# A change to a kernel

A Trainium2 kernel in raw Bass. Each change is traced through the code before it is run; then its result is given, and at the end why.

## The inputs

The reference program's inputs, by name, type and shape:

~~~text
x: float32 [16, 512, 256]
adj: int32 [16, 512, 512]
L0_gnn_Wq: float32 [256, 256]
L0_gnn_Wk: float32 [256, 256]
L0_gnn_Wv: float32 [256, 256]
L0_gnn_Wg: float32 [256, 512]
L0_gnn_bg: float32 [256]
L0_ffn_router_w: float32 [256, 8]
L0_ffn_Wg: float32 [8, 256, 512]
L0_ffn_Wu: float32 [8, 256, 512]
L0_ffn_Wd: float32 [8, 512, 256]
L0_ffn_Sg: float32 [256, 512]
L0_ffn_Su: float32 [256, 512]
L0_ffn_Sd: float32 [512, 256]
~~~

## The kernel

This version passes the check below. Parts that the changes do not touch are left out, as marked.

~~~python
from collections import namedtuple
from contextlib import ExitStack
import concourse.bass as bass
from concourse import mybir
P = 128
F32 = mybir.dt.float32
F32R = mybir.dt.float32r
BF16 = mybir.dt.bfloat16
I32 = mybir.dt.int32
U32 = mybir.dt.uint32
U16 = mybir.dt.uint16
ALU = mybir.AluOpType
ACT = mybir.ActivationFunctionType
AX_X = mybir.AxisListType.X
LN_EPS = 1e-5
MASKED = -1e30
BLOCK = 512
XW = 256 + 8
UNIT_AT = {"L0": 0, "M0": 1, "Q1": 2, "K1": 4, "V0": 6, "V1": 8, "C0": 10, "C1": 11, "R0": 12, "Z0": 14, "Z1": 15, "Z2": 16,
           "Z3": 17, "P0": 18, "P1": 19, "Q0": 22, "K0": 24, "X0": 29, "X1": 30}
HALVES = "QKV"
ACT_AT = {"exp": 5}
TURNED_BY_VECTOR = (14, 22)
DVE_AT = {"choose": 3, "mark": 4, "weigh": 6, "place": 14, "stat": 12, "var": 12, "bias0": 4, "bias1": 16, "gate": (17, 19),
          "x1": (18, 20), "stat2": (19, 21), "var2": 23}
POOL_AT = {"diff": 8, "x1": 10, "rstd": 12, "xn": 13, "rstd2": 24, "xn2": 25}
SCATTER_AT = {16 + j: j for j in range(8)}
SEAM_BANKS = {"L0": 5, "M0": 5, "C0": 4, "C1": 5, "R0": 4, "Z0": 5, "Z1": 4, "Z2": 5, "Z3": 4, "X0": 5, "X1": 4}
LAST_BANKS = {"L0": 5, "M0": 4, "R0": 5}
SEAM_HEAD = 4
SEAM_BEHIND = {"M0": "L0", "C1": "M0", "R0": "C0", "Z0": "C1", "Z1": "R0", "Z2": "Z0", "Z3": "Z1", "X0": "Z2", "X1": "Z3"}
LAST_BEHIND = {"L0": "X0", "M0": "X1", "R0": "L0"}
SEAM_RANKS = 14
SHARED_ORDER = (1, 0, 2)
SHARED_HIGH = {11: 1, 15: 0, 17: 2}
SHARED_LOW = {12: (1, 0), 13: (1, 1), 16: (0, 0), 17: (0, 1), 22: (2, 0), 24: (2, 1)}
FIRST_HIGH, FIRST_LOW = 24, 26
COUNT, SPLIT, TABLES, HALF_TABLES = 7, 8, 9, 10
Attention = namedtuple("Attention", "sync tensor scalar vector pool unit RT s_done t_free t_full pv s_rt g_full g_free "
                                    "s_st s_ref s_xnst")
Experts = namedtuple("Experts", "sync tensor scalar vector pool count")
def seam(nb, slots, count, slot, step, prepare=None):
    for b in range(-1, nb):
        for p in range(slots):
            slot(b, p)
            if prepare is not None and b == nb - 1:
                prepare(p)
    for p in range(SEAM_HEAD):
        slot(nb, p)
    groups = [[(nb, p), (nb, p + 1)] for p in range(SEAM_HEAD, slots, 2)] + [[(nb + 1, 0)]]
    groups += [[(nb + 1, p), (nb + 1, p + 1)] for p in range(1, slots - 1, 2)]
    for n in range(count):
        for q in range(4):
            step(n, q)
            if 4 * n + q < len(groups):
                for b, p in groups[4 * n + q]:
                    slot(b, p)
def attention_phase(nc, sems, held, banks, x, adj, wqkv, wgate, bg, router_w, xn_dram, x1_dram, xt2_dram, xg_dram,
                    ident, msum, xn2, xs, idx, s_scat, region):
    NB, N, D = x.shape
    NT = N // P
    NH = 8
    DK = D // NH
    KF = D // P
    HPT = P // DK
    SCALE = float(DK) ** -0.5
    E = router_w.shape[1]
    TURN = 3
    EXP = 1
    EVAC = 4
    PV = 12
    BACK = 21
    RING = 8
    GRP = 4
    TB_ = 2 * GRP
    HALF = 2 * P
    POS = NH * NT
    if True:
        def sb(name, shape, dt=F32):
            return held.enter_context(nc.sbuf_tensor(name, shape, dt))
        def sem(name):
            return sems.enter_context(nc.semaphore(name))
        S = banks[0:2]
        T = banks[2:4]
        C = banks[4]
        G = banks[5:8]
        QH, QL, KH, KL = range(4)
        SR = 3 * DK
# ... lines 89 to 194 left out
        RT_MAX = NT
        RT_IX = RT_MAX + NT
        RT_EF = RT_IX + 1
        RT_OH = RT_EF + 1
        RT_MB = RT_OH + 1
        RT_DL = RT_MB + 1
        RT_MSD = RT_DL + 1
        RT_EA = RT_MSD + 1
        RT_W0 = RT_EA + 1
        RT_W1 = RT_W0 + 3
        RT_MS = RT_W1 + 1
        RT_PICK = RT_MS + 1
        RT_SLOT = RT_PICK + 1
        RT_IDX = RT_SLOT + 1
        RT = RT_IDX
# ... lines 210 to 213 left out
        UNITS = {p: name for name, p in sorted(UNIT_AT.items(), key=lambda x: x[1])}
        ORDER = list(UNITS.values())
        NU = len(ORDER)
        HI = [u for u in ORDER if u[0] in "PQKC"]
        EARLY = [u for u in ORDER if UNIT_AT[u] < UNIT_AT["C0"]]
        PIECES = {p: [] for p in range(POS)}
        END_AT = {}
        for u in ORDER:
            n_pieces = 2 if u[0] in HALVES else 1
            for piece in range(n_pieces):
                PIECES[UNIT_AT[u] + piece].append((u, piece, piece == n_pieces - 1))
            END_AT[u] = UNIT_AT[u] + n_pieces - 1
        DONE = {p: [u for u in ORDER if END_AT[u] == p] for p in range(POS)}
        def has(b, name, att, pre, post):
            kind = name[0]
            return (late(b) if kind in "RLM" else att if kind == "V" or name in ("Q1", "K1") else
                    post if kind in "CZX" else pre)
        def late(b):
            return b >= 2 if isinstance(b, int) else True
        def unit(b, name):
            return (b + 1) * NU + ORDER.index(name)
        def bank(b, name):
            if b >= NB:
                return banks[(SEAM_BANKS if b == NB else LAST_BANKS)[name]]
            return G[unit(b, name) % 3]
        def hi_index(b, name):
            return (b + 1) * len(HI) + HI.index(name)
        def flags(b):
            return (b + 1) % 2, 0 <= b < NB, b < NB - 1, 1 <= b <= NB
        def behind(b, p, lag, att):
            if p >= lag:
                return b, p - lag, att
            before = att if not isinstance(b, int) else 0 < b <= NB
            return b - 1, p - lag + POS, before
        def copied(n, by_vector):
            whole, rest = n // POS, n % POS
            v = whole * len(TURNED_BY_VECTOR) + sum(p < rest for p in TURNED_BY_VECTOR)
            return v if by_vector else n - v
        def tile_of(p):
            return p // 16, p // 8 % 2, p % GRP, 2 * (p // 8 % 2) + p % 8 // GRP
        def pieces(b, p):
            if b == 0:
                return [u for u in PIECES[p] if u[0] not in EARLY]
            if b == NB and p == UNIT_AT["R0"]:
                return [u for u in PIECES[p] if u[0] != "R0"]
            if b == NB and p == SEAM_RANKS:
                return [("R0", 0, True)] + PIECES[p]
            return PIECES[p]
        def done(b, p):
            return [u for u in DONE.get(p, []) if b != 0 or u not in EARLY]
        def first(b):
            return isinstance(b, int) and b == -1
        def send_head(eng, r, part=range(3)):
            m, j = r // HPT, r % HPT
            for rows in part:
                a, c = [(QH, KH), (QL, KH), (QH, KL)][rows]
                eng.dma_start(f32(stack[DK * rows:DK * rows + DK, r, :, :]),
                              f32(qk[DK * j:DK * j + DK, m, a:c + 1:c - a, :])).then_inc(s_ref[r], 16)
        def sync(sp):
# ... lines 273 to 280 left out
            def refs(batch, unit_done, heads):
                for r in heads:
                    sp.wait_ge(g_free, unit_done)
                    send_head(sp, r)
            def begin(b):
                par, att, pre, post = flags(b)
                B = b + 1
                A = b - 1
# ... lines 289 to 311 left out
                if att:
                    sp.wait_ge(s_full, b * POS)
                    sp.nop().then_inc(s_held_sp, 1)
                    refs(b, unit(b, "K1") + 1, range(GRP, NH))
            def end(b):
                par, att, pre, post = flags(b)
                B = b + 1
                A = b - 1
# ... lines 320 to 354 left out
        def tensor(pe):
            pe.wait_ge(s_const, 9)
            def split(out, lh, ll, rh, rl, first, last):
                pe.matmul(out, lh, rh, start=first, stop=False)
                pe.matmul(out, lh, rl, start=False, stop=False)
                return pe.matmul(out, ll, rh, start=False, stop=last)
            def turn(out, src, kf):
                for i in range(NT):
                    last = pe.transpose(out[:, P * i:P * i + P], src[:, i, P * kf:P * kf + P], ident[:, :])
                return last
            def do_unit(b, par, name, piece, end):
                B, A = b + 1, b - 1
# ... lines 367 to 369 left out
                if piece == 0 and not (isinstance(b, int) and b == -1 and ORDER.index(name) < 2):
                    if b == NB + 1 and name != "R0":
                        pe.wait_ge(g_free, unit(NB, LAST_BEHIND[name]) + 1)
                    elif b == NB + 1:
                        pe.wait_ge(g_free, unit(b, LAST_BEHIND[name]) + 1)
                    elif b == NB and name in SEAM_BEHIND:
                        pe.wait_ge(g_free, unit(b, SEAM_BEHIND[name]) + 1)
                    elif b < NB:
                        pe.wait_ge(g_free, unit(b, name) - 2)
                    elif name == "L0":
                        pe.wait_ge(g_free, unit(b, name) - 1)
                if name[0] == "P":
# ... lines 382 to 423 left out
                elif name[0] == "M":
                    pe.wait_ge(g_free, unit(b, "L0") + 1)
                    last = pe.transpose(o[:, 0:P], lgt[:, :], ident[:, :])
                elif name[0] == "R":
# ... lines 428 to 437 left out
            def at(b, p):
# ... lines 439 to 476 left out
                if was and ep % TB_ == 0:
                    g, r = ep // 16, ep // TB_ % 2
                    if ep == 0:
                        pe.wait_ge(g_free, unit(eb, "V1") + 1)
                    if r == 0 and not (isinstance(eb, int) and eb == 0 and g == 0):
                        pe.wait_ge(s_norm, eb * 2 + g)
                    pe.wait_ge(t_free, copied(eb * POS + ep + TB_, False))
                    if any(ep <= q < ep + TB_ for q in TURNED_BY_VECTOR):
                        pe.wait_ge(t_freev, copied(eb * POS + ep + TB_, True))
                    for kt in range(NT):
                        for j in range(GRP):
                            last = pe.matmul(C[DK * j:DK * j + DK, HALF * r:HALF * r + HALF],
                                             v[:, kt, GRP * g + j, :], pt[r][:, j, kt, :],
                                             start=kt == 0, stop=kt == NT - 1)
                    last.then_inc(pv, 1)
                eb, ep, was = behind(b, p, BACK + 1, att)
                if was and ep % 16 == 0:
                    g = ep // 16
                    pe.wait_ge(s_ct, eb * 2 + g + 1)
                    for i in range(NT):
                        last = pe.transpose(C[:, P * i:P * i + P], ct[g][:, P * i:P * i + P], ident[:, :])
                    last.then_inc(b_full, 1)
            return at
        def scalar(act):
            zf = z[:, :, :].rearrange("p i d -> p (i d)")
            df = diff[:, :, :].rearrange("p i d -> p (i d)")
            def evacuate(b, par, name):
                B, A = b + 1, b - 1
                o = bank(b, name)
                k = int(name[1])
                act.wait_ge(g_full, unit(b, name) + 1)
                if name[0] in "ZLM":
                    act.wait_ge(g_free, unit(b, name))
                if name[0] == "P":
                    act.activation(xt_h[par][:, k, :], o[:, :], ACT.Copy).then_inc(g_hi, 1)
                elif name[0] in "QK":
                    if name[0] == "Q":
                        for h in range(GRP * k, GRP * k + GRP):
                            act.wait_ge(s_ref[h], (B - k) * 48)
                    act.activation(qk[:, k, QH if name[0] == "Q" else KH, :], o[:, :], ACT.Copy).then_inc(g_hi, 1)
                elif name[0] == "Z":
                    act.wait_ge(s_st, A * 32)
                    act.activation(z[:, k, :], o[:, 0:D], ACT.Tanh, scale=0.5).then_inc(g_free, 1)
                elif name[0] == "C":
                    act.activation(ct_h[:, k, :], o[:, :], ACT.Copy).then_inc(g_hi, 1)
                elif name[0] == "L":
                    act.wait_ge(g_full, unit(b - 1, "M0") + 1)
                    act.activation(lgt[:, :], o[:, 0:P], ACT.Copy).then_inc(g_free, 1)
                elif name[0] == "M":
                    act.wait_ge(s_rt, (b - 2) * RT)
                    act.activation(lg[:, :, :], o[:, 0:P].rearrange("p (i c) -> p i c", c=DK)[:, :, 0:E],
                                   ACT.Copy).then_inc(g_free, 1)
            def pass_by(b, name):
                act.wait_ge(g_full, unit(b, name) + 1)
                if name in HI:
                    act.wait_ge(g_hi, hi_index(b, name))
                else:
                    act.wait_ge(g_free, unit(b, name))
                act.nop().then_inc(g_hi if name in HI else g_free, 1)
            def second_choice(A):
                act.wait_ge(s_rt, A * RT + RT_DL)
                act.activation(el[:, :], dl[:, :], ACT.Exp).then_inc(s_el, 1)
            def at(b, p):
                par, att, pre, post = flags(b)
                A = b - 1
                if first(b) and p == UNIT_AT["P0"] + 1:
                    act.wait_ge(s_w, 80)
                    act.activation(wqkv_h[:, 0, :], zf[:, 0:3 * D], ACT.Copy).then_inc(s_set, 1)
                    act.activation(wqkv_h[:, 1, :], df[:, 0:3 * D], ACT.Copy).then_inc(s_set, 1)
                if first(b) and p == UNIT_AT["P1"] + 2:
                    act.activation(wg_h[:, :, :], x1[:, :, :], ACT.Copy).then_inc(s_set, 1)
                for name in ["L0"] if b > NB and p == 0 else [] if b > NB and p == 1 else done(b, p - 1):
                    if name[0] in "RVX":
                        pass
                    elif has(b, name, att, pre, post):
                        evacuate(b, par, name)
                    else:
                        pass_by(b, name)
                eb, ep, was = behind(b, p, EVAC, att)
                if was and ep not in TURNED_BY_VECTOR:
                    n = eb * POS + ep
                    act.wait_ge(t_full, n + 1)
                    if ep % TB_ == 0 and (not isinstance(eb, int) or eb > 0 or ep >= 16):
                        act.wait_ge(pv, eb * 4 + ep // TB_ - 1)
                    g, r, j, tq = tile_of(ep)
                    act.activation(pt[r][:, j, :, P * (tq % 2):P * (tq % 2) + P],
                                   T[ep % 2][:, :].rearrange("p (k q) -> p k q", q=P),
                                   ACT.Copy).then_inc(t_free, 1)
                eb, ep, was = behind(b, p, EXP, att)
                if was:
                    n = eb * POS + ep
                    i = ep % RING
                    g, r, j, tq = tile_of(ep)
                    if ep % 16 == 0 and (not isinstance(eb, int) or eb > 0):
                        act.wait_ge(s_norm, eb * 2 + g - 1)
                    act.wait_ge(s_done, n + 1)
                    act.activation(pf[i][:, :], pf[i][:, :], ACT.Exp, bias=nmax[:, i:i + 1], scale=-1.0,
                                   accum_out=den[:, g, tq, j:j + 1]).then_inc(p_exp, 1)
                eb, ep, was = behind(b, p, BACK, att)
                if was and ep % 16 == 0:
                    g = ep // 16
                    act.wait_ge(pv, eb * 4 + 2 * g + 2)
                    if not (isinstance(eb, int) and eb == 0):
                        act.wait_ge(b_full, eb * 2 + g - 1)
                    act.activation(ct[g][:, :], C[:, :], ACT.Copy).then_inc(s_ct, 1)
                if p == ACT_AT["exp"] and late(b):
                    second_choice(b - 2)
                if first(b) and p == POS - 1:
                    par0, att0, pre0, post0 = flags(0)
                    for name in EARLY:
                        if has(0, name, att0, pre0, post0):
                            if name[0] != "V":
                                evacuate(0, par0, name)
                        else:
                            pass_by(0, name)
            return at
        def vector(dve):
            zf = z[:, :, :].rearrange("p i d -> p (i d)")
            df = diff[:, :, :].rearrange("p i d -> p (i d)")
            dve.memset(f32(pick2[:, :]), 0.0).then_inc(s_pick, 1)
            dve.wait_ge(s_pick, 1)
            dve.memset(f32(pick2[0:2, :]), 1.0).then_inc(s_set, 1)
            dve.memset(rw_wide[:, :, :], 0.0).then_inc(s_pick, 1)
            def split_qkv(k):
                dve.wait_ge(s_set, 2 + k)
                dve.tensor_tensor(wqkv_l[:, k, :], (df if k else zf)[:, 0:3 * D], f32(wqkv_h[:, k, :]),
                                  ALU.subtract).then_inc(s_lo, 1)
            def prepare():
                dve.memset(msum[:, :], 0.0).then_inc(s_rt0, 1)
                dve.wait_ge(s_const, 9)
                dve.tensor_scalar(xs_meta[:, :, 3], tok_i[:, :], -float(N), None, ALU.add).then_inc(s_rt0, 1)
                dve.tensor_copy(iota_e[:, :], iota_i[:, :]).then_inc(s_rt0, 1)
                dve.wait_ge(s_rt0, 3)
                dve.tensor_scalar(start_e[:, :], iota_e[:, :], float(region), None, ALU.mult).then_inc(s_rt0, 1)
                dve.tensor_copy(bgh[:, :], bgt[:, :]).then_inc(s_set, 1)
                dve.wait_ge(s_pick, 2)
# ... lines 613 to 622 left out
            def scores_mask(b, par, k):
                B = b + 1
                dve.wait_ge(s_adj, B * 32 + 16 * k + 16)
                if not isinstance(b, int) or b >= 1:
                    dve.wait_ge(s_done, b * POS)
                dve.tensor_scalar(bias_q[par][:, 2 * k:2 * k + 2, :], adj_i[:, :, :], 0.0, MASKED,
                                  ALU.is_equal, ALU.mult).then_inc(s_bias, 1)
            def first_batch():
                dve.wait_ge(s_x, 16)
                statistics(xn, stats, s_stat, 0, range(NT))
                variance(stats, mv, vr, s_stat, 0)
                dve.wait_ge(s_rstd, 1)
                for i in range(NT):
                    dve.tensor_scalar(xn[:, i, :], xn[:, i, :], mv[:, i, 0:1], rstd[:, i:i + 1],
                                      ALU.subtract, ALU.mult).then_inc(s_xn, 1)
            def low(b, par, name):
                B, A = b + 1, b - 1
                o = bank(b, name)
                k = int(name[1])
                if name[0] in "PQKC":
                    dve.wait_ge(g_hi, hi_index(b, name) + 1)
                else:
                    dve.wait_ge(g_full, unit(b, name) + 1)
                dve.wait_ge(g_free, unit(b, name))
                if name[0] == "P":
                    dve.tensor_tensor(xt_l[par][:, k, :], o[:, :], f32(xt_h[par][:, k, :]), ALU.subtract).then_inc(g_free, 1)
                elif name[0] in "QK":
                    hi, lo = (QH, QL) if name[0] == "Q" else (KH, KL)
                    dve.tensor_tensor(qk[:, k, lo, :], o[:, :], f32(qk[:, k, hi, :]), ALU.subtract).then_inc(g_free, 1)
                elif name[0] == "C":
                    dve.tensor_tensor(ct_l[:, k, :], o[:, :], f32(ct_h[:, k, :]), ALU.subtract).then_inc(g_free, 1)
                elif name[0] == "V":
                    if not isinstance(b, int) or b >= 1:
                        dve.wait_ge(pv, b * 4)
                        dve.nop().then_inc(s_held_dve, 1)
                    dve.tensor_copy(v[:, 2 * k:2 * k + 2, :, :].rearrange("p i h d -> p (i h) d"),
                                    o[:, :].rearrange("p (j d) -> p j d", d=DK)).then_inc(g_free, 1)
                elif name[0] == "X":
                    dve.wait_ge(s_mix, A * 4 + 3)
                    dve.nop().then_inc(s_held_dve, 1)
                    dve.tensor_copy(zf[:, N * k:N * k + N], o[:, :]).then_inc(g_free, 1)
                elif name[0] == "R":
                    dve.tensor_tensor(posb[:, :, :], o[:, 0:NT * E].rearrange("p (i e) -> p i e", e=E),
                                      start_e[:, :].rearrange("p (o e) -> p o e", o=1).to_broadcast([P, NT, E]),
                                      ALU.add).then_inc(g_free, 1)
            def skip(b, name):
                if name in HI:
                    dve.wait_ge(g_hi, hi_index(b, name) + 1)
                else:
                    dve.wait_ge(g_full, unit(b, name) + 1)
                dve.wait_ge(g_free, unit(b, name))
                dve.nop().then_inc(g_free, 1)
            def statistics(src, st, s, base, tiles):
                if 0 in tiles:
                    dve.wait_ge(s, base)
                for i in tiles:
                    dve.bn_stats(st[:, i, :], src[:, i, :]).then_inc(s, 1)
            def variance(st, m, va, s, base):
                dve.wait_ge(s, base + NT)
                dve.nop().then_inc(s_held_dve, 1)
                for i in range(NT):
                    dve.bn_aggr(m[:, i, :], st[:, i, :]).then_inc(s, 1)
                dve.wait_ge(s, base + 2 * NT)
                dve.tensor_scalar(va[:, :], m[:, :, 1], LN_EPS, None, ALU.add).then_inc(s, 1)
            def normalise(b, g):
                dve.wait_ge(b_full, b * 2 + g + 1)
                dve.wait_ge(p_exp, b * POS + 16 * g + 16)
                if g == 0 and (not isinstance(b, int) or b >= 1):
                    dve.wait_ge(s_d, b * 2)
                    dve.nop().then_inc(s_held_dve, 1)
                    dve.wait_ge(g_full, unit(b, "C1") + 1)
                    dve.nop().then_inc(s_held_dve, 1)
                dve.reciprocal(rden[:, g, :, :], den[:, g, :, :]).then_inc(s_den, 1)
                dve.wait_ge(s_den, b * 2 + g + 1)
                dve.tensor_tensor(c_tok[:, :, P * g:P * g + P].rearrange("p i (j d) -> p i j d", d=DK),
                                  C[:, :].rearrange("p (i j d) -> p i j d", j=GRP, d=DK),
                                  rden[:, g, :, :].rearrange("p i (j o) -> p i j o", o=1)
                                  .to_broadcast([P, NT, GRP, DK]), ALU.mult).then_inc(s_norm, 1)
            def choose(A):
                rt = A * RT
                dve.wait_ge(g_free, unit(A + 2, "M0") + 1)
                dve.wait_ge(s_rt, rt)
                dve.nop().then_inc(s_held_dve, 1)
# ... lines 706 to 712 left out
                dve.tensor_copy(ef[:, :, :], ix8[:, :, 0:2]).then_inc(s_rt, 1)
            def mark(A):
                rt = A * RT
                dve.wait_ge(s_rt, rt + RT_EF)
                oh = onehot[:, :, :]
                dve.tensor_tensor(oh, ef[:, :, :].rearrange("p i (k o) -> p (i k) o", o=1)
                                  .to_broadcast([P, 2 * NT, E]),
                                  iota_e[:, :].rearrange("p (o e) -> p o e", o=1)
                                  .to_broadcast([P, 2 * NT, E]), ALU.is_equal).then_inc(s_rt, 1)
                dve.wait_ge(s_rt, rt + RT_OH)
                ohk = oh.rearrange("p (i k) e -> p i k e", k=2)
                dve.tensor_tensor(mb[:, :, :], ohk[:, :, 0, :], ohk[:, :, 1, :], ALU.add).then_inc(s_rt, 1)
                dve.tensor_tensor(dl[:, :], mx8[:, :, 1], mx8[:, :, 0], ALU.subtract).then_inc(s_rt, 1)
                dve.wait_ge(s_rt, rt + RT_MB)
                dve.tensor_reduce(msd[:, :], mb[:, :, :].rearrange("p i e -> p e i"), AX_X,
                                  ALU.add).then_inc(s_rt, 1)
            def weigh(A):
                rt = A * RT
                wv = xs_meta[:, :, 0:2]
                dve.wait_ge(s_el, A + 1)
                dve.wait_ge(s_scat, A * 16 * 2 * NT)
                dve.tensor_scalar(ea[:, :], el[:, :], 1.0, None, ALU.add).then_inc(s_rt, 1)
                dve.wait_ge(s_rt, rt + RT_EA)
                dve.reciprocal(wv[:, :, 0], ea[:, :]).then_inc(s_rt, 1)
                dve.wait_ge(s_rt, rt + RT_W0)
                dve.tensor_copy(xs_meta[:, :, 2], ef[:, :, 0]).then_inc(s_rt, 1)
                dve.tensor_scalar(xs_meta[:, :, 3], xs_meta[:, :, 3], float(N), None, ALU.add).then_inc(s_rt, 1)
                dve.tensor_tensor(wv[:, :, 1], el[:, :], wv[:, :, 0], ALU.mult).then_inc(s_rt, 1)
            def place(b, par):
                rt = (b - 2) * RT
                dve.wait_ge(g_full, unit(b, "R0") + 1)
                low(b, par, "R0")
                dve.tensor_tensor(msum[:, :], msum[:, :], msd[:, :], ALU.add).then_inc(s_rt, 1)
                dve.wait_ge(g_free, unit(b, "R0") + 1)
                oh = onehot[:, :, :].rearrange("p (i k) e -> p i k e", k=2)
                dve.tensor_tensor(pick[:, :, :, :], oh, posb[:, :, :].rearrange("p i (o e) -> p i o e", o=1)
                                  .to_broadcast([P, NT, 2, E]), ALU.mult).then_inc(s_rt, 1)
                dve.wait_ge(s_rt, rt + RT_PICK)
                sv = slot[:, :]
                dve.tensor_reduce(sv, pick[:, :, :, :].rearrange("p i k e -> p (i k) e"), AX_X,
                                  ALU.add).then_inc(s_rt, 1)
                dve.wait_ge(s_rt, rt + RT_SLOT)
                dve.tensor_copy(idx[:, :, :].rearrange("p i k -> p (i k)"), sv).then_inc(s_rt, 1)
            def at(b, p):
                par, att, pre, post = flags(b)
                B, A = b + 1, b - 1
                if att:
                    n = b * POS + p
                    r = p % RING
                    tq = tile_of(p)[3]
                    if p - EVAC in TURNED_BY_VECTOR:
                        ep = p - EVAC
                        dve.wait_ge(t_full, b * POS + ep + 1)
                        if b > 0 or ep >= 16:
                            dve.wait_ge(pv, b * 4 + ep // TB_ - 1)
                        gv, rv, jv, tv = tile_of(ep)
                        dve.tensor_copy(pt[rv][:, jv, :, P * (tv % 2):P * (tv % 2) + P],
                                        T[ep % 2][:, :].rearrange("p (k q) -> p k q", q=P)).then_inc(t_freev, 1)
                    dve.wait_ge(s_full, n + 1)
                    if p == 0:
                        dve.wait_ge(s_bias, b * 2 + 2)
                    if not isinstance(b, int) or b > 0 or p >= RING:
                        dve.wait_ge(t_full, n + 1 - RING)
                    dve.nop().then_inc(s_held_dve, 1)
                    dve.tensor_tensor_reduce(pf[r][:, :], S[p % 2][:, :], bias_q[1 - par][:, tq, :], -SCALE,
                                             -3.0 * MASKED, ALU.add, ALU.min,
                                             nmax[:, r:r + 1]).then_inc(s_done, 1)
                for name in done(b, p - 2):
                    if name[0] in "PQKC" and has(b, name, att, pre, post):
                        low(b, par, name)
                    elif name[0] in "PQKC" or (name == "R0" and not late(b)):
                        skip(b, name)
                for name in done(b, p - 1):
                    if name[0] in "VX" and has(b, name, att, pre, post):
                        low(b, par, name)
                    elif name[0] in "VX":
                        skip(b, name)
                eb, ep, was = behind(b, p, BACK + 2, att)
                if was and ep % 16 == 0:
                    normalise(eb, ep // 16)
                if first(b):
                    if p == UNIT_AT["P0"] - 3:
                        first_batch()
                    if p in (UNIT_AT["P0"] + 1, UNIT_AT["P0"] + 2):
                        split_qkv(p - UNIT_AT["P0"] - 1)
                    if p == UNIT_AT["P1"] + 2:
                        scores_mask(b, par, 0)
                    if p == END_AT["K0"] + 3:
                        scores_mask(b, par, 1)
                    if p == POS - 1:
                        par0, att0, pre0, post0 = flags(0)
                        for name in EARLY:
                            if has(0, name, att0, pre0, post0):
                                low(0, par0, name)
                        prepare()
                    return
                if pre and p == DVE_AT["stat"]:
                    dve.wait_ge(s_x, B * 16 + 16)
                    statistics(xn, stats, s_stat, B * (2 * NT + 1), range(NT))
                if pre and p == DVE_AT["var"]:
                    dve.wait_ge(s_xn, B * NT)
                    variance(stats, mv, vr, s_stat, B * (2 * NT + 1))
                if pre and p in (DVE_AT["bias0"], DVE_AT["bias1"]):
                    scores_mask(b, par, 0 if p == DVE_AT["bias0"] else 1)
                for half in range(2):
                    hs = slice(half * NT * D // 2, (half + 1) * NT * D // 2)
                    if post and p == DVE_AT["gate"][half]:
                        dve.wait_ge(g_free, unit(b, "Z3" if half else "Z1") + 1)
                        dve.wait_ge(s_d, A * 2 + 2)
                        dve.scalar_tensor_tensor(out=df[:, hs], in0=zf[:, hs], scalar=1.0, in1=df[:, hs],
                                                 op0=ALU.add, op1=ALU.mult).then_inc(s_mix, 1)
                    if post and p == DVE_AT["x1"][half]:
                        dve.wait_ge(s_mix, A * 4 + 2 * half + 1)
                        x1f = x1[:, :, :].rearrange("p i d -> p (i d)")
                        dve.scalar_tensor_tensor(out=x1f[:, hs], in0=df[:, hs], scalar=0.5, in1=x1f[:, hs],
                                                 op0=ALU.mult, op1=ALU.add).then_inc(s_mix, 1)
                    if post and p == DVE_AT["stat2"][half]:
                        dve.wait_ge(s_mix, A * 4 + 2 * half + 2)
                        statistics(x1, stats2, s_stat2, A * (2 * NT + 1), (2 * half, 2 * half + 1))
                if post and p == DVE_AT["var2"]:
                    dve.wait_ge(s_xn2, A * NT)
                    variance(stats2, mv2, vr2, s_stat2, A * (2 * NT + 1))
                if late(b) and p == DVE_AT["choose"]:
                    choose(b - 2)
                if late(b) and p == DVE_AT["mark"]:
                    mark(b - 2)
                if late(b) and p == DVE_AT["weigh"]:
                    weigh(b - 2)
                if late(b) and p == DVE_AT["place"]:
                    place(b, par)
            return at
        def pool(pool):
# ... lines 845 to 861 left out
            def scatter(A, j):
                if j == 0:
                    pool.wait_ge(s_rt, A * RT + RT_IDX)
                    pool.nop().then_inc(s_held_pool, 1)
                    pool.wait_ge(s_halves, A * 2 + 2)
                    pool.wait_ge(s_gap, 1)
                i, k = j // 2, j % 2
                pool.indirect_dma_start(
                    out=xg_dram, out_offset=bass.IndirectOffsetOnAxis(ap=idx[:, i, k:k + 1], axis=0),
                    in_=xs[:, i, :], in_offset=None).then_inc(s_scat, 16)
            def at(b, p):
                par, att, pre, post = flags(b)
                B, A = b + 1, b - 1
                if p in SCATTER_AT and 2 <= b <= NB:
                    if att:
                        pool.wait_ge(s_full, b * POS + p)
# ... lines 878 to 921 left out
def ffn_phase(nc, sems, held, banks, att, w_dram, xt2_dram, x1_dram, xg_dram, out, ident, msum, s_scat, nb, slots,
              region, experts, inter):
    D = out.shape[1]
    TOKENS = nb * BLOCK
    KF = D // P
    MT = inter // P
    NT = BLOCK // P
    SH = nb
    HB = BLOCK // 2
    NHALF = experts - 1
    NF = ((2 * TOKENS + experts * (HB - 1)) // HB - NHALF) // 2
    NPAIR = NHALF // 2
    NL = NF + NPAIR
    NR = NF + NHALF
    NBLK = SH + NR
    assert NHALF % 2 == 1 and 2 * NF + NHALF == (2 * TOKENS + experts * (HB - 1)) // HB
    GU = 2 * KF * inter
    WC = GU + MT * D
    CH = WC // 3
    assert CH == KF * inter == MT * D
    assert SH % 2 == 0 and NR % 2 == 1 and NT % 2 == 0
    MAXB = TOKENS // BLOCK
    def is_half(r):
        return r in (5, 11, 16, 22, 27, 33) or r == NR - 1
    def tiles(n):
        return NT // 2 if n >= SH and is_half(n - SH) else NT
    def place_of(r):
        halves = sum(is_half(q) for q in range(r))
        return halves if is_half(r) else r - halves
    def acc(r):
        return 16 * sum(tiles(SH + q) for q in range(r))
    assert sum(is_half(r) for r in range(NR)) == NHALF
    W0, W1, WE, WT = range(4)
    UNUSED = experts * region
    if True:
        def sb(name, shape, dt=F32):
            return held.enter_context(nc.sbuf_tensor(name, shape, dt))
        def sem(name):
            return sems.enter_context(nc.semaphore(name))
        GB, UB, TB, OB = banks[0:2], banks[2:4], banks[4:6], banks[6:8]
# ... lines 962 to 1025 left out
        RING = 4
# ... lines 1027 to 1060 left out
        TB_N = 20
        TH_N = 15
        K0 = 9
        K1 = K0 + 8
        TK = 5
        SW = 1
        def flags(n):
            return n % 2, n < SH, None if n == 0 else n <= SH, None if n == NBLK - 1 else n < SH - 1
        def flat(s):
            return xb[s][:, :, :].rearrange("p i w -> p (i w)")[:, 0:KF * BLOCK]
        def parts(n, shared):
            return 0 if shared else (n - SH) * 3 + 3
        def wslot(s, shared):
            return SW if shared else s
# ... lines 1075 to 1106 left out
            def run_of(t, n):
                return (t[n * BLOCK:n * BLOCK + BLOCK] if isinstance(n, int) else
                        t[bass.ds(n * BLOCK, BLOCK)]).rearrange("(i p) d -> p i d", i=NT)
            def load_shared(n, s):
                sp.dma_start(flat(s), xt2_dram[n] if isinstance(n, int) else
                             xt2_dram[bass.ds(n, 1)].rearrange("o p c -> p (o c)")).then_inc(s_xb[s], 16)
            def load_x1(n, s):
                sp.dma_start(x1b[s][:, :, :], run_of(x1_dram, n)).then_inc(s_x1b[s], 16)
            def load_weights(n, s):
                r = n - SH
                c = place_of(r)
                e = sp.value_load((htab_e if is_half(r) else tab_e)[0:1, c:c + 1], min_val=0, max_val=experts - 1)
                sp.dma_start(raw[s][:, :], w_dram[bass.ds(e, 1)].rearrange("o p c -> p (o c)")).then_inc(s_raw[s], 16)
            def load_routed(n, s):
                r, tl = n - SH, tiles(n)
                c = place_of(r)
                row = sp.value_load((htab_r if is_half(r) else tab_r)[0:1, c:c + 1], min_val=0,
                                    max_val=UNUSED + (HB if is_half(r) else 0))
                tokens = xg_dram[bass.ds(row, P * tl)]
                halves = tokens.bitcast(U16).rearrange("t (h c) -> (t h) c", h=2)
                words = flat(s).bitcast(U16).rearrange("p (k w) -> p k w", k=KF)
                sp.dma_start_transpose(words[:, :, 0:2 * P * tl], halves[:, 0:D]).then_inc(s_xb[s], 16)
                sp.dma_start(xm[s][:, 0:tl, :], f32(tokens)[:, XW - 4:XW].rearrange("(i p) c -> p i c", p=P)
                             ).then_inc(s_xm[s], 16)
            def weights(now):
                for h in range(len(att.s_ref)):
                    if h // 4 == (0 if now == (0, 1) else 1):
                        sp.wait_ge(att.s_ref[h], nb * 48)
                for part in now:
                    c = slice(CH * part, CH * part + CH)
                    sp.dma_start(raw[SW][:, c], w_dram[experts, :, c]).then_inc(s_raws[part], 16)
            def first():
                sp.wait_ge(att.s_st, (nb - 2) * 32)
                sp.wait_ge(att.s_done, (nb - 1) * slots)
                load_shared(0, 0)
            def second():
                sp.wait_ge(att.s_done, nb * slots)
                load_shared(1, 1)
                sp.wait_ge(att.pv, nb * 4)
                load_x1(0, 0)
                load_x1(1, 1)
# ... lines 1148 to 1192 left out
            def end():
                for t in range(2):
                    sp.wait_ge(s_yb[t], SH // 2 * 16)
            return weights, first, second, body, end
        def tensor(pe):
            def split(out_, lh, ll, rh, rl, first, last):
                pe.matmul(out_, lh, rh, start=first, stop=False)
                pe.matmul(out_, lh, rl, start=False, stop=False)
                return pe.matmul(out_, ll, rh, start=False, stop=last)
# ... lines 1202 to 1220 left out
            def down(n, s, shared):
# ... lines 1222 to 1224 left out
                for j in range(2):
                    if n == 0:
                        pe.wait_ge(att.g_free, att.unit(nb, "L0"))
                    else:
                        pe.wait_ge(s_y[j], n)
# ... lines 1230 to 1237 left out
            def count_tokens():
                pe.wait_ge(s_ones, 1)
                pe.wait_ge(att.s_rt, nb * att.RT)
                pe.wait_ge(att.g_free, att.unit(nb + 1, "R0") + 1)
                pe.matmul(TB[0][:, 0:experts], fones[:, :], msum[:, :], start=True, stop=True).then_inc(s_cnt, 1)
            def quarter(n, q):
                s, shared, before, after = flags(n)
                if n == COUNT and q == 0:
                    count_tokens()
                gate_up(n, s, q, shared)
                if q == 1:
                    if before is not None:
                        down(n - 1, 1 - s, before)
                if n == NBLK - 1 and q == MT - 1:
                    down(n, s, False)
            return quarter
        def scalar(act):
            def high(n, s):
                act.wait_ge(s_xb[s], (n - s) * 8 + 16)
                if n >= 2:
                    act.wait_ge(u_full, (n - 1) * MT)
                cols = P * tiles(n)
                for k in range(KF):
                    act.activation(xh[s][:, k, 0:cols], flat(s)[:, BLOCK * k:BLOCK * k + cols],
                                   ACT.Copy).then_inc(x_hi, 1)
# ... lines 1263 to 1275 left out
            def silu(n, s, m):
                k0 = n * MT + m
                cols = P * tiles(n)
                act.wait_ge(g_full, k0 + 1)
                if not (isinstance(k0, int) and k0 < 2):
                    act.wait_ge(s_am, k0 - 1)
                act.activation(sg[m % 2][:, 0:cols], GB[m % 2][:, 0:cols], ACT.Silu).then_inc(s_sg, 1)
                act.wait_ge(s_am, k0 + 1)
                act.activation(ah[s][:, m, 0:cols], am[m % 2][:, 0:cols], ACT.Copy).then_inc(s_ah, 1)
            def prepare(p):
                if p == FIRST_HIGH:
                    high(0, 0)
            def quarter(n, q):
                s, shared, before, after = flags(n)
                silu(n, s, q)
                if q == 1:
                    if after is not None:
                        high(n + 1, 1 - s)
                    if before is False:
                        out_(n - 1, 1 - s, n <= SH + 2)
                if n == NBLK - 1 and q == MT - 1:
                    out_(n, s, False)
            return prepare, quarter
        def vector(dve):
            step = [0]
            def chain(ins):
                step[0] += 1
                ins.then_inc(s_tb, 1)
                dve.wait_ge(s_tb, step[0])
            def over(a, shape, pattern):
                return a.rearrange(pattern, o=1).to_broadcast(shape)
            def high(s, part):
                c = slice(CH * part, CH * part + CH)
                dve.tensor_copy(wh[s][:, c], raw[s][:, c]).then_inc(s_wh, 1)
            def low(s, part, before):
                dve.wait_ge(s_wh, before + part + 1)
                c = slice(CH * part, CH * part + CH)
                dve.tensor_tensor(wl[s][:, c], raw[s][:, c], f32(wh[s][:, c]), ALU.subtract).then_inc(s_wl, 1)
            def low_half(s, part, half):
                c = slice(CH * part + CH // 2 * half, CH * part + CH // 2 * (half + 1))
                dve.wait_ge(s_wh, SHARED_ORDER.index(part) + 1)
                made = dve.tensor_tensor(wl[s][:, c], raw[s][:, c], f32(wh[s][:, c]), ALU.subtract)
                if half == 1:
                    made.then_inc(s_wl, 1)
            def high_routed(n, s, part):
                dve.wait_ge(s_raw[s], (n - SH - s) * 8 + 16)
                if not (isinstance(n, int) and n == SH):
                    if part < 2:
                        dve.wait_ge(u_full, (n - 1) * MT)
                    else:
                        dve.wait_ge(y_full, (n - 1) * 2)
                high(s, part)
            def low_routed(n, s, part):
                low(s, part, parts(n, False))
            def low_x(n, s):
                for k in range(KF):
                    dve.wait_ge(x_hi, n * 2 + k + 1)
                    cols = P * tiles(n)
                    dve.tensor_tensor(xl[s][:, k, 0:cols], flat(s)[:, BLOCK * k:BLOCK * k + cols], f32(xh[s][:, k, 0:cols]), ALU.subtract).then_inc(x_lo, 1)
            def mul(n, s, m):
                k0 = n * MT + m
                dve.wait_ge(u_full, k0 + 1)
                dve.wait_ge(s_sg, k0 + 1)
                if not (isinstance(k0, int) and k0 < 2):
                    dve.wait_ge(s_al, k0 - 1)
                cols = P * tiles(n)
                dve.tensor_tensor(am[m % 2][:, 0:cols], sg[m % 2][:, 0:cols], UB[m % 2][:, 0:cols],
                                  ALU.mult).then_inc(s_am, 1)
                dve.wait_ge(s_ah, k0 + 1)
                dve.tensor_tensor(al[s][:, m, 0:cols], am[m % 2][:, 0:cols], f32(ah[s][:, m, 0:cols]),
                                  ALU.subtract).then_inc(s_al, 1)
            def out_shared(n, s):
                dve.wait_ge(s_x1b[s], (n - s) * 8 + 16)
                if not isinstance(n, int) or n >= 2:
                    dve.wait_ge(s_yb[s], (n - s) * 8)
                for j in range(2):
                    dve.wait_ge(y_full, n * 2 + j + 1)
                    dve.tensor_tensor(yb[s][:, 2 * j:2 * j + 2, :], OB[j][:, :].rearrange("p (i d) -> p i d", d=D),
                                      x1b[s][:, 2 * j:2 * j + 2, :], ALU.add).then_inc(s_y[j], 1)
# ... lines 1355 to 1373 left out
            def count_blocks():
# ... lines 1375 to 1385 left out
                dve.memset(ones_e[:, :], 1.0).then_inc(s_k, 1)
                dve.wait_ge(s_k, K1)
                dve.tensor_scalar(est[:, :], ef[:, :], float(region), None, ALU.mult).then_inc(s_k, 1)
                dve.tensor_scalar(jr[:, :], jf[:, :], float(BLOCK), None, ALU.mult).then_inc(s_k, 1)
                dve.wait_ge(s_k, K1 + 2)
                dve.wait_ge(s_cnt, 1)
                chain(dve.tensor_copy(cnt[:, :], TB[0][:, 0:experts]))
                def count_over(limits, result):
                    chain(dve.tensor_tensor(cmp[:, :, :], over(cnt[:, :], [P, experts, MAXB], "p (e o) -> p e o"),
                                            over(limits[:, :], [P, experts, MAXB], "p (o k) -> p o k"), ALU.is_gt))
                    chain(dve.tensor_reduce(result[:, :], cmp[:, :, :], AX_X, ALU.add))
                count_over(kf_, nblk)
                count_over(kh_, full)
            def split_blocks():
                chain(dve.tensor_tensor(odd[:, :], nblk[:, :], full[:, :], ALU.subtract))
                chain(dve.tensor_tensor_scan(rank[:, :], ones_e[:, :], odd[:, :], 0.0, ALU.mult, ALU.add))
                chain(dve.scalar_tensor_tensor(out=lone[:, :], in0=rank[:, :], scalar=float(NHALF), in1=odd[:, :],
                                               op0=ALU.is_le, op1=ALU.mult))
                chain(dve.tensor_tensor(full[:, :], nblk[:, :], lone[:, :], ALU.subtract))
                chain(dve.tensor_tensor_scan(cum[:, :], ones_e[:, :], full[:, :], 0.0, ALU.mult, ALU.add))
                chain(dve.tensor_tensor(base[:, :], cum[:, :], full[:, :], ALU.subtract))
                chain(dve.scalar_tensor_tensor(out=shift[:, :], in0=base[:, :], scalar=float(BLOCK), in1=est[:, :],
                                               op0=ALU.mult, op1=ALU.subtract))
            def locate_blocks():
                jb = over(jf[:, :], [P, NL, experts], "p (j o) -> p j o")
                dve.tensor_tensor(ge0[:, :, :], jb, over(base[:, :], [P, NL, experts], "p (o e) -> p o e"),
                                  ALU.is_ge).then_inc(s_k, 1)
                chain(dve.tensor_tensor(ge1[:, :, :], jb, over(cum[:, :], [P, NL, experts], "p (o e) -> p o e"),
                                        ALU.is_ge))
                dve.wait_ge(s_k, K1 + 3)
                chain(dve.tensor_tensor(ge0[:, :, :], ge0[:, :, :], ge1[:, :, :], ALU.subtract))
                chain(dve.tensor_tensor(rows[:, :, :], over(jr[:, :], [P, NL, experts], "p (j o) -> p j o"),
                                        over(shift[:, :], [P, NL, experts], "p (o e) -> p o e"), ALU.subtract))
            def tables():
# ... lines 1420 to 1422 left out
                dve.tensor_tensor(ge1[:, :, :], ge0[:, :, :], over(ef[:, :], [P, NL, experts], "p (o e) -> p o e"),
                                  ALU.mult).then_inc(s_k, 1)
                dve.wait_ge(s_k, K1 + 6)
                dve.tensor_reduce(tef[:, :], ge1[:, :, :], AX_X, ALU.add).then_inc(s_k, 1)
                chain(dve.tensor_reduce(jr[:, :], rows[:, :, :], AX_X, ALU.add))
                dve.wait_ge(s_k, K1 + 7)
                chain(dve.tensor_tensor(trf[:, :], trf[:, :], jr[:, :], ALU.add))
                chain(dve.tensor_copy(tab_r[:, :], trf[:, :]))
                dve.tensor_copy(ends[:, :], tstart[:, :]).then_inc(s_k, 1)
                dve.wait_ge(s_k, K1 + 8)
                chain(dve.tensor_copy(tab_e[:, :], tef[:, :]))
                assert step[0] == TB_N, step
# ... lines 1435 to 1465 left out
            def prepare(p):
                if p in SHARED_HIGH:
                    part = SHARED_HIGH[p]
                    if part == SHARED_ORDER[0]:
                        dve.wait_ge(att.g_full, att.unit(nb - 1, "V1") + 1)
                        dve.wait_ge(att.s_xnst, nb * 16)
                    else:
# ... lines 1473 to 1509 left out
def f32(t):
    return t.bitcast(F32)
def program(nc, x, adj, wqkv, wgate, bg, router_w, w_all, out):
# ... lines 1513 to 1518 left out
    xn_dram = nc.dram_tensor("xn_dram", (tokens, d), F32, kind="Internal").ap()
    x1_dram = nc.dram_tensor("x1_dram", (tokens, d), F32, kind="Internal").ap()
    xt2_dram = nc.dram_tensor("xt2_dram", (nb, P, n * d // P), F32, kind="Internal").ap()
    xg_dram = nc.dram_tensor("xg_dram", (experts * region + BLOCK, XW), I32, kind="Internal").ap()
    with ExitStack() as ctx:
        def sb(name, shape, dt=F32):
            return ctx.enter_context(nc.sbuf_tensor(name, shape, dt))
# ... lines 1526 to 1530 left out
        banks = [ctx.enter_context(nc.psum_tensor(f"bank{i}", [P, 512], F32)) for i in range(8)]
        s_scat = ctx.enter_context(nc.semaphore("s_scat"))
# ... lines 1533 to 1562 left out
            def _(pe):
                seam(nb, slots, ffn.count, att.tensor(pe), ffn.tensor(pe))
            @block.scalar
            def _(act):
                slot = att.scalar(act)
                prepare, step = ffn.scalar(act)
                seam(nb, slots, ffn.count, slot, step, prepare)
            @block.vector
            def _(dve):
                slot = att.vector(dve)
                prepare, step = ffn.vector(dve)
                seam(nb, slots, ffn.count, slot, step, prepare)
            @block.gpsimd
            def _(pool):
                slot, scatter = att.pool(pool)
                for b in range(-1, nb + 2):
                    for p in range(slots):
                        slot(b, p)
                ffn.pool(pool, scatter)
def kernel(x, adj, L0_gnn_Wq, L0_gnn_Wk, L0_gnn_Wv, L0_gnn_Wg, L0_gnn_bg, L0_ffn_router_w,
# ... lines 1583 to 1586 left out
    def rows(w):
        w = np.asarray(w)
        e, k, n = w.shape
        return w.reshape(e, k // P, P, n).transpose(0, 2, 1, 3).reshape(e, P, k // P * n)
# ... lines 1591 to 1602 left out
    for name, a in arrays.items():
        a = np.ascontiguousarray(a)
        in_map[f"in_{name}"] = a
        args.append(nc.dram_tensor(f"in_{name}", a.shape, mybir.dt.from_np(a.dtype), kind="ExternalInput").ap())
    nb, n, d = arrays["x"].shape
    out = nc.dram_tensor("out_x", (nb * n + BLOCK, d), F32, kind="ExternalOutput").ap()
# ... lines 1609 to 1612 left out
~~~

## The check

Each version is built for the chip and then run in the instruction-level simulator with its race detector on. The run must end, and the outputs must be finite and agree with the reference within bounds. A version can fail by a data race, a semaphore race, a deadlock, NaN or inf, wrong values, a read of memory that it has not written, or a refusal by the build. The simulator fills memory that was never written with NaN and refuses most reads of bytes that still belong to an earlier tile.

## Change 1, to the kernel above

~~~diff
--- before.py
+++ after.py
@@ -16,12 +16,12 @@
 MASKED = -1e30
 BLOCK = 512
 XW = 256 + 8
-UNIT_AT = {"L0": 0, "M0": 1, "Q1": 2, "K1": 4, "V0": 6, "V1": 8, "C0": 10, "C1": 11, "R0": 12, "Z0": 14, "Z1": 15, "Z2": 16,
+UNIT_AT = {"Q1": 0, "L0": 2, "M0": 3, "K1": 4, "V0": 6, "V1": 8, "C0": 10, "C1": 11, "R0": 12, "Z0": 14, "Z1": 15, "Z2": 16,
            "Z3": 17, "P0": 18, "P1": 19, "Q0": 22, "K0": 24, "X0": 29, "X1": 30}
 HALVES = "QKV"
-ACT_AT = {"exp": 5}
+ACT_AT = {"exp": 7}
 TURNED_BY_VECTOR = (14, 22)
-DVE_AT = {"choose": 3, "mark": 4, "weigh": 6, "place": 14, "stat": 12, "var": 12, "bias0": 4, "bias1": 16, "gate": (17, 19),
+DVE_AT = {"choose": 5, "mark": 6, "weigh": 8, "place": 14, "stat": 12, "var": 12, "bias0": 4, "bias1": 16, "gate": (17, 19),
           "x1": (18, 20), "stat2": (19, 21), "var2": 23}
 POOL_AT = {"diff": 8, "x1": 10, "rstd": 12, "xn": 13, "rstd2": 24, "xn2": 25}
 SCATTER_AT = {16 + j: j for j in range(8)}
@@ -545,7 +545,7 @@
                     act.activation(wqkv_h[:, 1, :], df[:, 0:3 * D], ACT.Copy).then_inc(s_set, 1)
                 if first(b) and p == UNIT_AT["P1"] + 2:
                     act.activation(wg_h[:, :, :], x1[:, :, :], ACT.Copy).then_inc(s_set, 1)
-                for name in ["L0"] if b > NB and p == 0 else [] if b > NB and p == 1 else done(b, p - 1):
+                for name in done(b, p - 1) + ["L0"] if b > NB and p == UNIT_AT["L0"] else [] if b > NB and p == UNIT_AT["M0"] else done(b, p - 1):
                     if name[0] in "RVX":
                         pass
                     elif has(b, name, att, pre, post):
@@ -777,7 +777,7 @@
                     dve.tensor_tensor_reduce(pf[r][:, :], S[p % 2][:, :], bias_q[1 - par][:, tq, :], -SCALE,
                                              -3.0 * MASKED, ALU.add, ALU.min,
                                              nmax[:, r:r + 1]).then_inc(s_done, 1)
-                for name in done(b, p - 2):
+                for name in done(b, p - (2 if b <= NB else 1)):
                     if name[0] in "PQKC" and has(b, name, att, pre, post):
                         low(b, par, name)
                     elif name[0] in "PQKC" or (name == "R0" and not late(b)):
~~~

### Trace

1. The diff, in order.
   - `UNIT_AT`: Q1 moves from slots 2-3 to 0-1, L0 from 0 to 2, M0 from 1 to 3. `ORDER` begins Q1, L0, M0, so unit numbers and the `G` bank rotation change.
   - `ACT_AT` exp goes 5→7. `DVE_AT` choose/mark/weigh go 3/4/6→5/6/8.
   - Scalar `at`: for b > NB, slot 2 handles `done(b, 1) + ["L0"]` and slot 3 nothing.
   - Vector `at`: P/Q/K/C and early R0 work lags one slot, not two, for b > NB. Semaphores touched: `g_full`, `g_hi`, `g_free`.

2. Unit numbering. NU stays 19; indices are Q1 0, L0 1, M0 2, K1 3. `HI` stays Q1, K1, C0, ..., so `hi_index` is unchanged. The block asserts fit nb = 16 (experts 8, NR 39).
   - Is each rotated bank free? `pe.wait_ge(g_free, unit(b, name) - 2)` covers unit-3, the bank's previous user. K1 waits for Q1, whose bank it reuses.
   - At b = -1 indices 0 and 1 would skip the wait and M0's would be for 0, but by `has` all three units are absent there. This closes.

3. Batch 0. `EARLY` is Q1, L0, M0, K1, V0, V1. Scalar evacuates Q1, then `pass_by` L0 needs `g_free >= unit(0,"L0")`. Vector's `low(0, par0, "Q1")` supplies it after `g_hi`. Both loops follow `EARLY`, so they agree.

4. Middle batch, b = 2. Q1 ends in slot 1. Scalar evacuates it in slot 2; vector's `done(b, p - 2)` runs `low` in slot 3. Scalar takes L0 in slot 3 and waits `g_free >= unit(2,"L0") = 58`, which is Q1's free.
   - PE issues M0 in slot 3 under `pe.wait_ge(g_free, unit(b, "L0") + 1)`, so it waits for scalar slot 3, hence for vector slot 3.
   - Does this close a cycle? Vector slot 3 first does `dve.wait_ge(s_full, n + 1)`, needing PE's score of slot 3. A score issued ahead of M0 in the slot leaves no cycle; the reverse order hangs. That part of PE's `at` is left out.
   - L0's own operand wait is also left out; a wait for everything before L0 would now include Q1. Neither is settled by a printed line.

5. Routing chain. M0 is evacuated by scalar in slot 4 and choose waits `unit(A + 2, "M0") + 1` in slot 5. Mark in 6 raises `RT_DL`, exp follows in 7, weigh waits `s_el` in 8, place stays at 14. The `s_rt` increments keep their order. R0 at PE slot 12 comes after mark. This closes.

6. Q1's buffers. `evacuate` waits `s_ref[h] >= (B - 1) * 48` for heads 4 to 7, sent by `begin(b-1)` after K1 of that batch. Starting two slots earlier changes no count. The `xt` halves come from P0/P1 of the previous round, below the `g_free` floor of Q1.

7. Seam, b = 16. unit(16,"L0") = 324. PE waits `unit - 1 = 323`, so X1 of b = 15 (unit 322) is freed; bank 5's previous user X0 is 321, also freed. Q1 is passed by scalar in slot 2 and skipped by vector in slot 3; no score wait applies as `att` is false.
   - `down` now waits 324 instead of 323, reached in slot 3, before any step.
   - Slots 4 and 5 follow step (0,0) on PE, scalar and vector, and choose in 5 meets M0 freed in scalar slot 4. No cycle.

8. Last round, b = 17. Groups are (0), (1,2), (3,4), ... between steps. Precedence gives `done + ["L0"]` at slot 2 only, so Q1 is passed before L0.
   - L0 needs Q1's free: vector's lag of one skips Q1 in slot 2, the same group. With lag two it would stand in slot 3 behind another step.
   - Slot 3's `[]` drops the second L0; M0 falls in slot 4.
   - Is any skip lost at the lag change? END slots 30 and 31 hold only X1, handled by the other loop. K1 is skipped at 6, C0 at 11, C1 at 12; the frees remain in unit order.
   - `LAST_BEHIND` has no Q1 entry, but the old slot 2 passed through the same line, so the omitted lines must keep an absent unit from it.

9. Bank reuse at the end. L0 in bank 5 waits X0, M0 in bank 4 waits X1, R0 in bank 5 waits L0. Place at slot 14 falls at step 5, before `count_tokens` at step 7. The Trainium skill's PSUM page requires ordering by bank and quadrant, which these waits give.

10. Weighing. No race, skipped increment or wrong count appears. The riskiest new dependence is PE's M0 on vector slot 3 through Q1; the order of score and unit in that slot is not printed. The last-round edits close the corresponding seam hang, through `done(b, p - (2 if b <= NB else 1))`. The forecast is a pass, with deadlock as the residual risk.

Verdict before the run: it passes the check (chance of passing: 66 in 100).

### Result

The version passed the check.

## Why change 1 passed

A near version deadlocked:

~~~text
DeadlockException: Deadlock detected!
simulate(): machine quiescent with 31 timeline(s) still parked — deadlock:
  core 0 I-11570: parked on SemWait { wait: SyncWait { sync_type: semaphore, id: 114, ant_name: Some("g_free"), wait_mode: sem_ge_imm, wait_value: Some(344), wait_reg: None }, receive_overhead_ns: 29 }
  core 0 I-20294: parked on SemWait { wait: SyncWait { sync_type: semaphore, id: 114, ant_name: Some("g_free"), wait_mode: sem_ge_imm, wait_value: Some(343), wait_reg: None }, receive_overhead_ns: 4 }
[cut]
~~~

From that version to this one:

~~~diff
--- before.py
+++ after.py
@@ -546,5 +546,5 @@
                 if first(b) and p == UNIT_AT["P1"] + 2:
                     act.activation(wg_h[:, :, :], x1[:, :, :], ACT.Copy).then_inc(s_set, 1)
-                for name in ["L0"] if b > NB and p == UNIT_AT["L0"] else [] if b > NB and p == UNIT_AT["M0"] else done(b, p - 1):
+                for name in done(b, p - 1) + ["L0"] if b > NB and p == UNIT_AT["L0"] else [] if b > NB and p == UNIT_AT["M0"] else done(b, p - 1):
                     if name[0] in "RVX":
                         pass
@@ -778,5 +778,5 @@
                                              -3.0 * MASKED, ALU.add, ALU.min,
                                              nmax[:, r:r + 1]).then_inc(s_done, 1)
-                for name in done(b, p - 2):
+                for name in done(b, p - (2 if b <= NB else 1)):
                     if name[0] in "PQKC" and has(b, name, att, pre, post):
                         low(b, par, name)
~~~

The place most at risk is round b = 17. With `NU` 19, `unit(17, …)` gives Q1 342, L0 343, M0 344. Scalar's `evacuate` of L0 waits `g_free` 343, so Q1's `nop` on vector must come first. That `skip` itself waits for `g_hi` from scalar's `pass_by`.

Two edited lines keep this. `done(b, p - 1) + ["L0"]` at slot 2 makes scalar pass Q1 before L0. The lag of one makes vector skip Q1 in slot 2.

The near version's list held only `["L0"]`. Slot 2 is the only one that would process Q1, so Q1's `g_hi` increment never came, vector could not have passed `skip` had it reached it, and `g_free` stayed at 342. The message's waits fit: 343 is likely scalar's L0, 344 likely PE's M0 through `unit(b, "L0") + 1`.

Its lag of two would deadlock by itself (not run): scalar waits in slot 2, before its next `silu`. Vector must pass the next `mul`, which waits `s_sg`, before slot 3 skips Q1. The run does not separate the two faults; both are closed here. The deciding rule comes from the code: units are freed in unit order through one counter, so each unit must be passed by every engine on whose increment its free depends before a later unit's wait needs it.

On a chip. No chip run of this version is shown, and a pass in the simulator leaves that open.

The trace in hindsight. The forecast was right. Step 8 decided it: it found both last-round lines, with Q1 passed before L0 on scalar and skipped in the same group on vector. Step 4's score-against-M0 order and L0's operand wait rested on left-out lines, as did step 8's inference that an absent unit never reaches `LAST_BEHIND`; the pass settles all three for the simulator. Step 2's nb = 16, taken from the asserts, is confirmed by 343 and 344. Step 10 ranked the steady-round M0 wait as the riskiest, while the near run failed in the last round; step 10 quotes only the vector line for it, though step 8 has both.

To carry over. When units of a shared free counter are reordered, check the special-cased rounds too: every engine on whose increment an absent unit's free depends must still pass that unit, and must do so before the step that another engine's wait for it blocks.
